# A change to a kernel

A Trainium2 kernel in raw Bass for eight cores. Each change is traced through the code before it is run; then its result is given, and at the end why.

## The inputs

From the reference program:

~~~python
kernel_name = 'mk_decoder_preln_d2_seqx_r8_a4bdd4'
~~~

The reference program's inputs, by name, type and shape, before any split over the cores:

~~~text
x: float32 [128, 64, 128]
ctx_1024: float32 [128, 64, 128]
mask_BxSxS2_ff0: float32 [128, 64, 64]
L0_attn_Wq: float32 [128, 128]
L0_attn_bq: float32 [128]
L0_attn_Wk: float32 [128, 128]
L0_attn_bk: float32 [128]
L0_attn_Wv: float32 [128, 128]
L0_attn_bv: float32 [128]
L0_attn_Wo: float32 [128, 128]
L0_attn_bo: float32 [128]
L0_attn_phase: float32 [16, 3]
L0_attn_threshold: float32 []
L0_attn_temperature: float32 []
L0_ffn_gate_w: float32 [8, 128]
L0_ffn_gate_b: float32 [8]
L0_ffn_w1: float32 [8, 256, 128]
L0_ffn_b1: float32 [8, 256]
L0_ffn_w3: float32 [8, 256, 128]
L0_ffn_b3: float32 [8, 256]
L0_ffn_w2: float32 [8, 128, 128]
L0_ffn_b2: float32 [8, 128]
L0_ffn_sw1: float32 [256, 128]
L0_ffn_sb1: float32 [256]
L0_ffn_sw3: float32 [256, 128]
L0_ffn_sb3: float32 [256]
L0_ffn_sw2: float32 [128, 128]
L0_ffn_sb2: float32 [128]
L1_attn_basis_w: float32 [64, 128]
L1_attn_core: float32 [64, 64]
L1_attn_head_residual: float32 [16, 64, 64]
L1_attn_v_w: float32 [128, 128]
L1_attn_v_b: float32 [128]
L1_attn_o_w: float32 [128, 128]
L1_attn_o_b: float32 [128]
L1_xattn_ln_g: float32 [128]
L1_xattn_ln_b: float32 [128]
L1_xattn_cln_g: float32 [128]
L1_xattn_cln_b: float32 [128]
L1_xattn_Wq: float32 [128, 1024]
L1_xattn_Wkv: float32 [128, 128]
L1_xattn_Wout: float32 [1024, 128]
L1_xattn_W1: float32 [128, 1024]
L1_xattn_W2: float32 [512, 128]
L1_ffn_w12: float32 [8, 512, 128]
L1_ffn_w3: float32 [8, 128, 256]
L1_ffn_gate_w: float32 [8, 128]
~~~

## The kernel

This version passes the check below. Parts that the changes do not touch are left out, as marked.

~~~python
import math
from contextlib import ExitStack, contextmanager
import concourse.bass as bass
from concourse import mybir
F32 = mybir.dt.float32
F32R = mybir.dt.float32r
ALU = mybir.AluOpType
ACT = mybir.ActivationFunctionType
AX = mybir.AxisListType
CORES = 8
WHOLE_BATCH, S, D = 128, 64, 128
B = WHOLE_BATCH // CORES
TOK = B * S
P = 128
TILE = 2 * S
NT = TOK // TILE
ST = 512
JT = ST // TILE
H = 16
HD = D // H
HK = H * S
# ... lines 22 to 25 left out
def apart(eng, sem):
    eng.sem_inc(sem, 1)
# ... lines 28 to 41 left out
        def sb(part, shape, dtype=F32):
            return ctx.enter_context(nc.sbuf_tensor(f"{name}_{part}", shape, dtype))
# ... lines 44 to 50 left out
def chain_of(eng, sem, steps, alone):
# ... lines 52 to 54 left out
    def then(instruction, before=False):
# ... lines 56 to 59 left out
        if before:
            apart(eng, alone)
# ... lines 62 to 67 left out
def each(ticks, fn, later=0):
    return [(tick + later, 1, lambda _, k=k: fn(k)) for k, tick in enumerate(ticks)]
# ... lines 70 to 74 left out
def layer_norm(sb, sems, name, n, twice=False):
# ... lines 76 to 78 left out
    stats_done, moments_done, inverting, shift_done, power_set, apart_dve, apart_pool = sems(*(
        f"{name}_{x}" for x in ("stats_done", "moments_done", "inverting", "shift_done", "power_set", "apart_dve", "apart_pool")))
# ... lines 81 to 84 left out
    def measure(dve, rows, i):
# ... lines 86 to 89 left out
        apart(dve, apart_dve)
# ... lines 91 to 93 left out
    def invert(pool, i):
        at = slice(i * n, (i + 1) * n)
        start, then = chain_of(pool, inverting, STEPS, apart_pool)
        start(i)
        pool.wait_ge(moments_done, i + 1)
        apart(pool, apart_pool)
# ... lines 100 to 107 left out
    def invert_first(pool):
        at = slice(0, n)
        start, then = chain_of(pool, inverting, STEPS, apart_pool)
        start(0)
        pool.wait_ge(moments_done, 1)
        apart(pool, apart_pool)
        then(pool.tensor_scalar(spread[:, at], moments[:, at, 1], 1.0, EPS, ALU.mult, ALU.add))
        then(pool.tensor_tensor(rstd[:, at], spread[:, at], power[:, :], ALU.pow))
        apart(pool, inverting)
# ... lines 117 to 121 left out
    def apply(eng, out, rows, i, done, vector=False, of=range(n)):
        eng.wait_ge(shift_done, i + 1)
        for t in (i * n + k for k in of):
# ... lines 125 to 127 left out
            else:
                last = eng.activation(out(t), rows(t), ACT.Identity, bias=shift[:, of_tile], scale=rstd[:, of_tile])
        last.then_inc(done, 1)
    return set_up, measure, invert, apply, invert_first, shift_first
def first_layer(nc, io, kept, early):
    with phase(nc, "one") as (sb, ps, sem, sems, open_block):
        HP, W = H // 2, HD + 1
        E, EX, Y, R, RING, UP_RING = 8, 9, 10, 3, 5, 6
# ... lines 136 to 139 left out
        ident, wq, wk, wv, wo = (project_w[:, n * P:(n + 1) * P] for n in range(5))
        bq, bk, bv = (project_w[:, 5 * P + n:5 * P + n + 1] for n in range(3))
        head_mask = project_w[:, 5 * P + 3:5 * P + 3 + HP]
        x, q_all, vblock, scored, e, bias = kept.x, early.q_all, early.vblock, early.scored, early.e, early.bias
        down_memory = sb("down_memory", [P, EX * D])
# ... lines 145 to 147 left out
        pt = pt_memory[:, :].rearrange("p (u k) -> p u k", k=HK)
# ... lines 149 to 162 left out
        thr, tmp = (project_w[:, 5 * P + 3 + HP + D + n:5 * P + 3 + HP + D + n + 1] for n in range(2))
        angles, turns, pair = sb("angles", [P, 2, HH]), sb("turns", [P, 2, HH]), sb("pair", [P, HH])
        inv_t, bound, least, warm = (sb(n, [P, 1]) for n in ("inv_t", "bound", "least", "warm"))
        bv_wide, brow, bo = sb("bv_wide", [P, P]), sb("brow", [P, D]), project_w[:, 5 * P + 3 + HP:5 * P + 3 + HP + D]
        r_memory = sb("r_memory", [P, 2 * ST])
# ... lines 168 to 174 stand in the diff
        up_b, down_b = sb("up_b", [P, EX, 4]), sb("down_b", [P, D])
        not_first = sb("not_first", [P, JT * E])
        xnT, xnT_high, xnT_low = kept.xnT, kept.xnT_high, kept.xnT_low
        LR = S
        core, core_t = (kept.latent_w[:, n * LR:(n + 1) * LR] for n in range(2))
        heads = kept.latent_w[:, 2 * LR:].rearrange("r (h s) -> r h s", s=LR)
        basis_t = kept.weights[:, SECOND_W[0]:sum(SECOND_W[:2])]
# ... lines 182 to 184 left out
        cw = sb("cw", [P, NT, EX])
        bank = ps("bank", [P, 8, ST])
        S_BANK, PT_BANK, O_BANK, T_BANK, Q_BANK, K_BANK = 0, 2, 4, 5, 6, 7
        Y_BANK, R_BANK = Q_BANK, K_BANK
        H_BANK, EXPERT_BANK, FRONT_BANK, C_BANK = 0, 5, 7, O_BANK
        s_ps = bank[:, S_BANK:S_BANK + 2, :].rearrange("p b t -> p (b t)")
        pt_ps = bank[:, PT_BANK:PT_BANK + 2, :].rearrange("p b t -> p (b t)")
# ... lines 192 to 198 left out
        up_in = [sem(f"up_in{g}") for g in range(EX // R)]
        step, angles_done, sines, cleared = sems("step", "angles_done", "sines", "cleared")
        warm_set, warmed, bound_ready, factors_ready, mask_done, mask_parted_high, mask_parted_low, xn_dve = sems(
            "warm_set", "warmed", "bound_ready", "factors_ready", "mask_done", "mask_parted_high", "mask_parted_low", "xn_dve")
# ... lines 203 to 215 left out
        up_high_ready, up_low_ready, h_done, first_ready, product_ready, gate_clamped, linear_clamped, gated_ready, hidden_ready, expert_done, weighed_ready, added = sems(
                "up_high_ready", "up_low_ready", "h_done", "first_ready", "product_ready", "gate_clamped", "linear_clamped",
# ... lines 218 to 222 left out
        apart_pool, apart_dve, same_set = sems("apart_pool", "apart_dve", "same_set")
# ... lines 224 to 227 left out
        scale = HD ** -0.5
        BODY, LATER, ADD_LATER = 10, 3, 4
        LOGITS = (BODY, BODY + 5)
        MIX = (BODY + 4, BODY + EX + 4)
        BY_DVE, BY_ACT, BY_POOL = (range(0, 4), range(0, 1)), (range(4, 5), range(1, 5)), (range(5, HP), range(5, HP))
        COMBINE, NEXT, ASK = 2, BODY + EX + ADD_LATER, BODY + 2 * EX
# ... lines 234 to 237 left out
        wide = lambda t: t[:, :, None].broadcast_to([P, JT, E])
        late = lambda tick, fn: ((tick, JT + 1, fn), (tick + JT + 2, NT - JT - 1, lambda k: fn(JT + 1 + k)))
        def values_of(s, c):
            copy = slice(c * S, (c + 1) * S)
            products = bank[copy, PT_BANK + s, :].rearrange("p (t g d) -> p t g d", g=HP, d=HD)
            return vblock[copy, s * B // 2:(s + 1) * B // 2, :, c * W:c * W + HD], products
        def output_of(m):
            s, ei = divmod(m, EX)
            return s * Y + ei + (ei >= BIASED)
        def outputs_with(m):
            return [output_of(m)] + ([output_of(m) + 1] if m % EX == BIASED - 1 else [])
        def expert_of(n):
            s, y = divmod(n, Y)
            return s, EX if y == BIASED else y - (y > BIASED)
# ... lines 252 to 255 left out
        def _(sp):
# ... lines 257 to 261 left out
            sp.dma_start(kept.latent_w[:, :], io["latent_w"][:, :]).then_inc(latent_in, 16)
            for dst, src in ((r_memory[:, :], io["ctxT"][:, :]), (decay[:, :], io["decay"][:, :])):
                sp.dma_start(dst, src).then_inc(ctx_in, 16)
            for dst, src in ((gate[:, :], io["gate0_T"][:, :]), (not_first[:, :], io["not_first"][:, :]),
                             (gate_b[:, :], io["gate0_b"].partition_broadcast(P)), (up_b[:, :, :], io["up0_b"][:, :, :]),
                             (down_b[0:EX, :], io["down0_b"][:, :])):
                sp.dma_start(dst, src).then_inc(moe_in, 16)
            for g in range(EX // R):
# ... lines 270 to 277 left out
            sp.dma_start(kept.weights[:, :], io["second_w"][:, :]).then_inc(next_in, 16)
        @block.gpsimd
        def _(pool):
# ... lines 281 to 284 left out
            pool.memset(vblock[:, :, :, :], 0.0).then_inc(cleared, 1)
            pool.wait_ge(cleared, 1)
            for c in range(2):
                last = pool.memset(vblock[c * S:(c + 1) * S, :, :, c * W + HD:c * W + W], 1.0)
            last.then_inc(cleared, 1)
            pool.wait_ge(cleared, 2)
# ... lines 291 to 297 stand in the diff
                apart(pool, apart_pool)
                for h in BY_POOL[s]:
                    last = pool.tensor_scalar(kblock[:, h, half(s)], k_all[:, half(s)], head_mask[:, h:h + 1], 0.0, ALU.mult, ALU.add)
                last.then_inc(spread_pool, 1)
            def bias_rows(s):
                pool.wait_ge(brow_ready, 1)
                apart(pool, apart_pool)
                pool.wait_ge(xn_ready, s + 1)
                apart(pool, apart_pool)
                if s == 0:
                    pool.wait_ge(xn_dve, 1)
                    apart(pool, apart_pool)
                rows = x[:, s * JT:(s + 1) * JT, :]
                pool.tensor_tensor(rows, rows, brow[:, None, :].broadcast_to([P, JT, D]), ALU.add).then_inc(rows_biased, 1)
            def part_rows(i):
                pool.wait_ge(front_high, i + 1)
                apart(pool, apart_pool)
                pool.wait_ge(front_ready, i + 1)
                apart(pool, apart_pool)
# ... lines 317 to 322 stand in the diff
                    wait(pool, added, n)
                    rows = x[:, (n // Y) * JT:(n // Y + 1) * JT, :]
                    pool.tensor_tensor(rows, weighed[:, n % RING], rows, ALU.add).then_inc(added, 1)
            sums = kept.sums[:, :].rearrange("p (h s) -> p h s", s=LR)
            mean, by_half = kept.mean[:, :], lambda hf: heads[:, hf * HP:(hf + 1) * HP, :]
            COMBINED = (
# ... lines 329 to 336 left out
                (lambda: pool.tensor_tensor(heads, heads, core[:, None, :].broadcast_to([P, H, LR]), ALU.add),))
# ... lines 338 to 345 left out
            spread_keys(0)
            at_ticks(pool, (6 + JT - 1, 1, lambda _: part_rows(JT - 1)), (5, NT, lambda i: expert_invert(pool, i)),
                     (2, 1, lambda _: spread_keys(1)),
                     (3, NT, lambda i: cross_invert(pool, i)), *late(6, lambda i: i == JT - 1 or part_rows(i)),
                     *each((2, 5), bias_rows), (BODY + ADD_LATER, 2 * EX - LAST, add), (NEXT, 2, lambda k: next_invert(pool, k)),
# ... lines 351 to 353 left out
        def _(pe):
            def mask_sums():
                pe.wait_ge(factors_ready, 1)
                for hf in range(2):
                    for c in range(2):
                        rows = slice(hf * S, hf * S + TERMS)
                        last = pe.matmul(s_ps[c * S:(c + 1) * S, hf * ST:(hf + 1) * ST], of_query[rows, :],
                                         factors[rows, :, :].rearrange("p h s -> p (h s)"), start=True, stop=True, tile_position=(hf * S, c * S))
                last.then_inc(mask_done, 1)
            def turn_rows(s):
# ... lines 364 to 367 left out
                for j in range(JT):
                    last = pe.transpose(bank[:, T_BANK, j * P:(j + 1) * P], xn0[:, s * JT + j, :], ident)
# ... lines 370 to 377 left out
            def project_values(s):
                for b in range(B // 2):
                    for c in range(2):
                        last = pe.matmul(bank[c * S:(c + 1) * S, PT_BANK + s, b * S:(b + 1) * S],
                                         xnT0[:, s, b * S:(b + 1) * S], by_pair(wv)[:, :, c, :], start=True, stop=True, tile_position=(0, c * S))
                last.then_inc(v_done, 1)
            def scores(i):
                if i % JT == 0:
                    s = i // JT
                    pe.wait_ge(q_ready, s + 1)
                    for spread in (spread_dve, spread_act, spread_pool):
                        pe.wait_ge(spread, s + 1)
                if i == 0:
                    pe.wait_ge(sines, 2)
                if i == 0:
                    pe.wait_ge(same_set, 1)
                wait(pe, shifted_ready, i)
                for b in range(2):
                    at = slice(i * TILE + b * S, i * TILE + (b + 1) * S)
                    for hf in range(2):
                        rows = slice(hf * S, (hf + 1) * S)
                        last = pe.matmul(s_ps[b * S:(b + 1) * S, hf * ST:(hf + 1) * ST], q_all[rows, at],
                                         kblock[rows, :, at], start=True, stop=False, tile_position=(hf * S, b * S))
                if i == 0:
# ... lines 402 to 409 stand in the diff
                    pe.matmul(bank[:, into, :], kept.same[:, :], kept.same[:, None, :].broadcast_to([P, 4, P]), start=True, stop=True)
            def busy_after_scores(_):
                pe.wait_ge(shifted_ready, NT)
                stay_busy(S_BANK, 4)
            def turn_weights(i):
# ... lines 415 to 418 left out
                for g in range(HP):
                    last = pe.transpose(pt_ps[:, g * P:(g + 1) * P], e[:, i % 2, g * P:(g + 1) * P], ident)
# ... lines 421 to 436 left out
            def turn_context(s):
# ... lines 438 to 440 left out
                for j in range(JT):
                    last = pe.transpose(bank[:, R_BANK, j * P:(j + 1) * P], r[:, s, j * P:(j + 1) * P], ident)
                last.then_inc(r_done, 1)
            def turn_outputs(i):
# ... lines 445 to 447 left out
                pe.transpose(bank[:, T_BANK, i % JT * P:(i % JT + 1) * P], ao[:, i, :], ident).then_inc(ao_done, 1)
# ... lines 449 to 454 left out
            def turn_front(i):
# ... lines 456 to 460 left out
                pe.transpose(bank[:, FRONT_BANK, i % JT * P:(i % JT + 1) * P], xn[:, i % 2, :], ident).then_inc(front_done, 1)
# ... lines 462 to 470 left out
            def turn_mix(s):
                pe.wait_ge(cw_ready, s + 1)
                for j in range(JT):
                    last = pe.transpose(bank[0:EX, C_BANK, j * P:(j + 1) * P], cw[:, s * JT + j, :], ident)
                last.then_inc(c_done, 1)
            def hidden_products(m):
                s, ei = divmod(m, EX)
# ... lines 478 to 484 left out
                for b in range(4):
                    if b % 2 == 0:
                        wait(pe, first_ready, 2 * m + b // 2 - 1)
                        wait(pe, product_ready, 2 * m + b // 2 - 1)
                    if m < 4 and b == 2:
                        stay_busy(H_BANK + b, 3)
                    product_of_parts(pe, bank[:, H_BANK + b, :], (up_high[:, ei, b, :], up_low[:, ei, b, :]),
                                     (xnT_high[:, half(s)], xnT_low[:, half(s)])).then_inc(h_done, 1)
            def outputs(m):
                for n in outputs_with(m):
# ... lines 495 to 500 left out
                    if y == EX:
# ... lines 502 to 504 left out
                    for j in range(JT):
                        at = slice(j * P, (j + 1) * P)
                        if y == EX:
                            last = pe.matmul(bank[:, EXPERT_BANK + n % 2, at], cwT[0:EX, at], down_b[0:EX, :], start=True, stop=True)
# ... lines 509 to 511 left out
            def turn_next(_):
# ... lines 513 to 515 left out
                for j in range(JT):
                    last = pe.transpose(bank[:, NEXT_BANK, j * P:(j + 1) * P], kept.xn[:, j, :], ident)
# ... lines 518 to 524 left out
            def ask(k):
                if k == 0:
                    pe.wait_ge(latent_step, LATENT_STEPS)
                    pe.wait_ge(next_keys, 1)
                    pe.wait_ge(first_ready, 4 * EX)
                    pe.wait_ge(product_ready, 4 * EX)
# ... lines 531 to 533 left out
                for hf in range(2):
                    n, at = 2 * k + hf, slice(hf * S, (hf + 1) * S)
                    for c in range(2):
                        last = pe.matmul(bank[c * S:(c + 1) * S, H_BANK + n % 4, :], heads[at, n + c * HP, :], kept.keys[at, half(0)],
                                         start=True, stop=True, tile_position=(hf * S, c * S))
                last.then_inc(ask_done, 1)
            mask_sums()
            pe.wait_ge(project_in, 16)
# ... lines 542 to 548 stand in the diff
                     (3, JT, turn_outputs), (1, NT, turn_weights), (3 + JT, JT, lambda k: turn_outputs(JT + k)),
                     (3, NT, project_outputs), (2, NT, weigh_values), *late(6, turn_front), (2, 2, turn_context),
                     *each(LOGITS[1:], lambda _: gate_logits(1)), *each(MIX, turn_mix),
                     (NEXT + 3, 1, turn_next), (NEXT + 4, 1, keys_next),
                     (BODY + LATER, 2 * EX - 1, outputs), (ASK + 1, 1, lambda _: outputs(2 * EX - 1)),
                     (ASK, 2, lambda k: [ask(2 * k + n) for n in range(2)]), (NT, BODY - NT, busy_after_scores))
            pe.wait_ge(c_ready, 2)
            stay_busy(C_BANK, 8)
        @block.vector
        def _(dve):
# ... lines 559 to 564 left out
            def reduce_angles():
# ... lines 566 to 569 left out
                then(dve.tensor_tensor(angles[:, :, :], phases, quarters[:, :, None].broadcast_to([P, 2, HH]), ALU.add))
# ... lines 571 to 577 left out
            def mask_factors():
                dve.wait_ge(sines, 1)
                then(dve.tensor_tensor(pair[:, :], angles[:, 0, :], angles[:, 1, :], ALU.mult))
                dve.tensor_tensor(factors, of_key[:, None, :].broadcast_to([P, HH, S]), pair[:, :, None].broadcast_to([P, HH, S]),
                                  ALU.mult).then_inc(factors_ready, 1)
            def temperature():
                then(dve.tensor_scalar(inv_t[:, :], tmp, 1e-6, None, ALU.add))
                then(dve.reciprocal(inv_t[:, :], inv_t[:, :]))
# ... lines 586 to 592 stand in the diff
                dve.tensor_scalar(k_all[:, half(s)], bank[:, K_BANK, :], bk, None, ALU.add).then_inc(k_ready, 1)
            def spread_keys(s):
                dve.wait_ge(k_ready, s + 1)
                for h in BY_DVE[s]:
                    last = dve.tensor_scalar(kblock[:, h, half(s)], k_all[:, half(s)], head_mask[:, h:h + 1], None, ALU.mult)
                last.then_inc(spread_dve, 1)
            def shift(i):
                dve.wait_ge(s_done, i + 1)
                dve.tensor_reduce(top[:, i % 2, :], by_head(s_ps), axis=AX.X, op=ALU.max).then_inc(topped, 1)
                dve.wait_ge(topped, i + 1)
                wait(dve, e_ready, i - 1)
                dve.tensor_tensor(by_head(scored[:, i % 2, :]), by_head(s_ps), top[:, i % 2, :, None].broadcast_to([P, H, S]), ALU.subtract)\
                    .then_inc(shifted_ready, 1)
            def normalise(i):
# ... lines 607 to 609 left out
                dve.tensor_tensor(ao[:, i, :].rearrange("p (h d) -> p h d", d=HD), o_ps[:, :, 0:HD],
                                  inv[:, i % 2, :, None].broadcast_to([P, H, HD]), ALU.mult).then_inc(out_ready, 1)
# ... lines 612 to 643 left out
            def route_pick(s):
# ... lines 645 to 649 left out
                then_route(dve.tensor_tensor(biased[:, :, :], score[:, :, :], gate_b[:, None, :].broadcast_to([P, JT, E]), ALU.add),
# ... lines 651 to 654 left out
            def route_mix(s):
                start_chain(s, PICKED)
                second = best[:, :, 1:2].broadcast_to([P, JT, E])
# ... lines 658 to 667 left out
                dve.scalar_tensor_tensor(out=cw[:, s * JT:(s + 1) * JT, 1:EX], in0=picked[:, :, :], scalar=1 / ALPHA, in1=score[:, :, :],
                                         op0=ALU.mult, op1=ALU.mult).then_inc(cw_ready, 1)
            def products(m):
                ei = m % EX
                for hf in range(2):
                    dve.wait_ge(first_ready, 2 * m + hf + 1)
# ... lines 674 to 699 left out
            def queries_next(n):
                dve.wait_ge(ask_done, n // 2 + 1)
                dve.tensor_scalar(kept.qT[:, n * ST:(n + 1) * ST], bank[:, H_BANK + n % 4, :], LR ** -0.5, None, ALU.mult).then_inc(ask_dve, 1)
# ... lines 703 to 712 left out
            dve.tensor_scalar(bqs[:, :], bq, scale, None, ALU.mult).then_inc(bias_scaled, 1)
            dve.wait_ge(x_in[1], 16)
            norm_measure(dve, row, 1)
            dve.tensor_copy(bv_wide[:, :], bv.broadcast_to([P, P])).then_inc(wide_ready, 1)
            keys(0)
            spread_keys(0)
            part_mask()
            at_ticks(dve, (3, NT, normalise), *each(LOGITS[:1], route_scores), (BODY, 2 * EX, products), (5, NT, cross), (0, NT, shift),
                     (BODY - 3, 3, lambda k: [part_up(UP_RING * k // 3 + n) for n in range(UP_RING // 3)]), (3, NT, residual),
                     (2, 1, lambda _: spread_keys(1)), (1, 1, bias_row), (0, 2, run_context),
                     *each(LOGITS[1:], lambda _: route_scores(1)), *each(LOGITS[:1], route_pick), *each(LOGITS[:1], route_mix, 1),
                     *each(LOGITS[1:], lambda _: route_pick(1), 2), *each(LOGITS[1:], lambda _: route_mix(1), 3),
                     (BODY + 3, EX - UP_RING, lambda k: part_up(UP_RING + k)),
                     (NEXT, 2, measure_next), (ASK, 1, lambda _: multiply(2 * EX - 1)), (ASK, 2, lambda k: [queries_next(HP // 2 * k + n) for n in (1, 3)]),
                     (ASK + 1, LAST, lambda k: add_last(2 * Y - LAST + k)))
        @block.scalar
        def _(act):
# ... lines 730 to 735 left out
            def normalise_front(i):
                wait(act, front_done, i - 1)
                expert_apply(act, lambda t: xn[:, t % 2, :], row, i, rows_ready)
            def evacuate_rows(s):
                act.wait_ge(t_done, s + 1)
                act.activation(xnT0[:, s, :], bank[:, T_BANK, :], ACT.Copy).then_inc(xnT_ready, 1)
# ... lines 742 to 744 left out
            def queries(s):
                act.wait_ge(bias_scaled, 1)
                act.wait_ge(q_done, s + 1)
                act.activation(q_all[:, half(s)], bank[:, Q_BANK, :], ACT.Identity, bias=bqs[:, 0:1], scale=scale).then_inc(q_ready, 1)
            def values(s):
                act.wait_ge(cleared, 2)
                act.wait_ge(v_done, s + 1)
                for c in range(2):
                    into, products = values_of(s, c)
                    last = act.activation(into, products, ACT.Copy)
                last.then_inc(values_ready, 1)
            def spread_keys(s):
                act.wait_ge(k_ready, s + 1)
                for h in BY_ACT[s]:
                    last = act.activation(kblock[:, h, half(s)], k_all[:, half(s)], ACT.Copy, scale=head_mask[:, h:h + 1])
                last.then_inc(spread_act, 1)
            def keys(s):
                act.wait_ge(k_done, s + 1)
                act.activation(k_all[:, half(s)], bank[:, K_BANK, :], ACT.Identity, bias=bk).then_inc(k_ready, 1)
            def mask_sigmoids():
                act.wait_ge(mask_done, 1)
                act.wait_ge(bound_ready, 1)
                act.activation(bias[:, :], s_ps, ACT.Sigmoid, bias=bound[:, 0:1], scale=inv_t[:, 0:1]).then_inc(sines, 1)
            def mask_logarithms():
                act.wait_ge(sines, 2)
# ... lines 770 to 776 stand in the diff
                act.activation(e[:, i % 2, :], scored[:, i % 2, :], ACT.Exp).then_inc(e_ready, 1)
            def evacuate_weights(i):
                act.wait_ge(pt_done, i + 1)
                wait(act, o_done, i - 1)
                act.activation(pt[:, i % 2, :], pt_ps, ACT.Copy).then_inc(pt_ready, 1)
            def square_context(s):
                act.wait_ge(ctx_in, 2 * 16)
                act.activation(r[:, s, :], r[:, s, :], ACT.Square).then_inc(squared, 1)
            def evacuate_context(s):
                act.wait_ge(r_done, s + 1)
                act.activation(rT[:, s * JT:(s + 1) * JT, :].rearrange("p t d -> p (t d)"), bank[:, R_BANK, :], ACT.Copy)\
                    .then_inc(rT_ready, 1)
            def evacuate_outputs(i):
                act.wait_ge(ao_done, i + 1)
                act.activation(aoT[:, tile(i)], bank[:, T_BANK, i % JT * P:(i % JT + 1) * P], ACT.Copy).then_inc(aoT_ready, 1)
            def front(i):
                act.wait_ge(front_done, i + 1)
                turned = bank[:, FRONT_BANK, i % JT * P:(i % JT + 1) * P]
                act.activation(xnT_high[:, tile(i)], turned, ACT.Copy).then_inc(front_high, 1)
                act.activation(xnT[:, tile(i)], turned, ACT.Copy).then_inc(front_ready, 1)
            def part_up(ei):
                act.wait_ge(up_in[ei // R], 16)
                act.activation(up_high[:, ei].rearrange("p b f -> p (b f)"), up[:, ei % UP_RING].rearrange("p b f -> p (b f)"), ACT.Copy)\
                    .then_inc(up_high_ready, 1)
            def route_exponentials(s):
                act.wait_ge(route, s * ROUTE + EXP_INPUT)
                act.activation(ex[:, :, :], shifted[:, :, :], ACT.Exp).then_inc(exped, 1)
            def evacuate_mix(s):
                act.wait_ge(c_done, s + 1)
                wait(act, expert_done, (s - 1) * Y + BIASED + 1)
                act.activation(cwT[0:EX, :], bank[0:EX, C_BANK, :], ACT.Copy, scale=ALPHA).then_inc(c_ready, 1)
            def body(m):
                ei = m % EX
                act.wait_ge(moe_in, 5 * 16)
                for hf in range(2):
                    act.wait_ge(h_done, 4 * m + 2 * hf + 1)
                    wait(act, product_ready, 2 * (m - R) + hf + 1)
                    act.activation(first[:, m % R, hf, :], bank[:, H_BANK + 2 * hf, :], ACT.Identity,
                                   bias=up_b[:, ei, 2 * hf:2 * hf + 1]).then_inc(first_ready, 1)
                if m:
                    gate(m - 1)
            def gate(m):
                act.wait_ge(gate_clamped, m + 1)
                wait(act, hidden_ready, m - R + 1)
                act.activation(gated[:, m % R, :], prod[:, m % R, 0, :], ACT.Silu, scale=ALPHA).then_inc(gated_ready, 1)
            def weigh(m):
                for n in outputs_with(m):
# ... lines 824 to 829 left out
                    if y in (0, EX):
                        last = act.activation(weighed[:, n % RING], product, ACT.Copy, scale=1.0 if y else 1 / ALPHA)
                    else:
                        for j in range(JT):
                            last = act.activation(weighed[:, n % RING, j, :], product[:, j, :], ACT.Copy,
                                                  scale=cw[:, s * JT + j, y:y + 1])
                    last.then_inc(weighed_ready, 1)
            def normalise_next(k):
                next_apply(act, lambda t: kept.xn[:, t, :], row, k, next_ready)
            def evacuate_next(_):
# ... lines 840 to 842 left out
                act.activation(xnT[:, half(0)], bank[:, NEXT_BANK, :], ACT.Copy).then_inc(next_rows, 1)
            def evacuate_keys(_):
                act.wait_ge(next_keys_done, 1)
                act.activation(kept.keys[:, half(0)], bank[:, NEXT_BANK, :], ACT.Copy).then_inc(next_keys, 1)
            def queries_next(n):
                act.wait_ge(ask_done, n // 2 + 1)
                act.activation(kept.qT[:, n * ST:(n + 1) * ST], bank[:, H_BANK + n % 4, :], ACT.Copy, scale=LR ** -0.5).then_inc(ask_act, 1)
# ... lines 850 to 857 left out
            mask_logarithms()
            normalise(1)
            queries(0)
            spread_keys(0)
            part_mask()
# ... lines 863 to 873 stand in the diff
    with phase(nc, "two") as (sb, ps, sem, sems, open_block):
        HP, W, KV, C, E = H // 2, HD + 1, 64, 4, 8
        RING, UP_RING, UP_GROUP = 3, 4, 2
        x, xn, xnT, xnT_high, xnT_low = kept.x, kept.xn, kept.xnT, kept.xnT_high, kept.xnT_low
        ident, basis_t, wv, wo, wkv, bo, bv, gain, offset, cgain, coffset = (
            kept.weights[:, sum(SECOND_W[:n]):sum(SECOND_W[:n + 1])] for n in range(len(SECOND_W)))
        bv_wide, brow, warm = sb("bv_wide", [P, P]), sb("brow", [P, D]), sb("warm", [P, 1])
        w_high, w_low, keys_all = kept.w_high, kept.w_low, kept.keys
        heads = kept.latent_w[:, 2 * S:].rearrange("r (h s) -> r h s", s=S)
        query_memory = kept.qT
        qT = carve(query_memory, 0, 2, HP, ST)
        first, hidden = carve(query_memory, 0, RING, 2, ST), carve(query_memory, RING * 2 * ST, RING, 2, ST)
        scored, e = (sb(n, [P, 2, HK]) for n in ("scored", "e"))
        top, total, inv = (sb(n, [P, 2, H]) for n in ("top", "total", "inv"))
        with ExitStack() as latent_only:
            early = lambda part, shape: latent_only.enter_context(nc.sbuf_tensor(f"two_{part}", shape, F32))
            vblock = early("vblock", [P, B, HP, 2 * W])
            causal, pt, wq = early("causal", [P, HK]), early("pt", [P, 2, HK]), early("wq", [P, HP, P])
# ... lines 892 to 898 left out
        mask, wout = kept.mask, sb("wout", [P, 2, HP, D])
# ... lines 900 to 913 left out
        S_BANK, PT_BANK, O_BANK, T_BANK, CONTEXT_BANK, YX_BANK, FRONT_BANK = 0, 2, 4, 5, 6, 6, 7
        FEED_BANKS, DOWN_BANK, H_BANK, EXPERT_BANK, LOGIT_BANK = (2, 4, 2, 4, 0, 0, 0, 0), (4, 0), 0, 4, (5, 6)
        s_ps, pt_ps = two_banks(S_BANK), two_banks(PT_BANK)
# ... lines 917 to 944 left out
        rows_ready, last_done, last_high, last_ready, last_low, logits_done, route, exped, cw_ready, up_high_ready, \
            up_low_ready, h_done, first_ready, hidden_ready, expert_done, added = sems(
                "rows_ready", "last_done", "last_high", "last_ready", "last_low", "logits_done", "route", "exped", "cw_ready",
                "up_high_ready", "up_low_ready", "h_done", "first_ready", "hidden_ready", "expert_done", "added")
        apart_pool, apart_dve = sems("apart_pool", "apart_dve")
# ... lines 950 to 952 left out
        WIDE, BODY, LATER = 11, 22, 2
# ... lines 954 to 957 left out
        LOGITS = (BODY + 1, BODY + 5)
# ... lines 959 to 963 left out
        wide = lambda t: t[:, :, None].broadcast_to([P, H, S])
        both_copies = [(c, slice(c * S, (c + 1) * S)) for c in range(2)]
        rows_of_half = lambda s: x[:, s * JT:(s + 1) * JT, :]
        def values_of(s, c):
            copy = slice(c * S, (c + 1) * S)
            products = bank[copy, PT_BANK + s, :].rearrange("p (t g d) -> p t g d", g=HP, d=HD)
            return vblock[copy, s * B // 2:(s + 1) * B // 2, :, c * W:c * W + HD], products
        ASK_BANKS = (5, 6, 7, 5, 6, 7, 5, 6) + (0, 1, 0, 1, 2, 3, 0, 1) + (5, 6, 7, 5, 6, 7, 5, 6)
# ... lines 972 to 974 left out
        def query_of(n):
            s, k = (n // HP + 1) % 2, n % HP
            scale, product = KV ** -0.5, bank[:, ASK_BANKS[n], :]
            if n // HP != 1:
                return qT[:, s, k, :], product, scale, ((k, half(s), slice(0, ST)),)
            pair, tokens = k // 4, ST // 2
            at = slice(pair * tokens, (pair + 1) * tokens)
            return qT[:, s, k % 4 * 2:k % 4 * 2 + 2, at], product.rearrange("p (g t) -> p g t", g=2), scale, \
# ... lines 983 to 988 left out
        def quarters(pe, i, keys):
# ... lines 990 to 1076 left out
        def _(pe):
            def stay_busy(into, count):
                for _ in range(count):
                    pe.matmul(bank[:, into, :], kept.same[:, :], kept.same[:, None, :].broadcast_to([P, 4, P]), start=True, stop=True)
# ... lines 1081 to 1162 left out
            def turn_outputs(i):
# ... lines 1164 to 1167 left out
                pe.transpose(bank[:, T_BANK, of_half(i)], ao[:, i, :], ident).then_inc(ao_done, 1)
            def project_outputs(i):
                pe.wait_ge(aoT_ready, i + 1)
                pe.matmul(bank[:, T_BANK, of_half(i)], aoT[:, tile(i)], wo, start=True, stop=True).then_inc(y_done, 1)
# ... lines 1172 to 1192 left out
            def turn_again(i):
# ... lines 1194 to 1198 left out
                pe.transpose(bank[:, FRONT_BANK, of_half(i)], xn[:, i, :], ident).then_inc(front_done, 1)
# ... lines 1200 to 1262 left out
            def turn_last(i):
# ... lines 1264 to 1268 left out
                pe.transpose(bank[:, FRONT_BANK, of_half(i)], xn[:, i, :], ident).then_inc(last_done, 1)
# ... lines 1270 to 1276 left out
            def hidden_products(m):
# ... lines 1278 to 1285 left out
                for b in range(4):
                    if b % 2 == 0:
                        wait(pe, first_ready, 2 * m + b // 2 - 1)
# ... lines 1289 to 1316 left out
        def _(dve):
# ... lines 1318 to 1322 left out
            def values(s):
                dve.wait_ge(v_done, s + 1)
                into, products = values_of(s, 0)
                dve.tensor_copy(into, products).then_inc(v_dve, 1)
            def queries(n):
                dve.wait_ge(q_done, n + 1)
                if n >= HP and n % HP < 2:
                    dve.wait_ge(s_done, n // HP * JT)
                into, products, scale, _ = query_of(n)
                dve.tensor_scalar(into, products, scale, None, ALU.mult).then_inc(q_dve, 1)
            def add_bias(i):
# ... lines 1334 to 1337 left out
                dve.tensor_tensor(scored[:, i % 2, :], s_ps, causal[:, :], ALU.add).then_inc(added_bias, 1)
                dve.wait_ge(added_bias, i + 1)
                dve.tensor_reduce(top[:, i % 2, :], by_head(scored[:, i % 2, :]), axis=AX.X, op=ALU.max).then_inc(topped, 1)
            def normalise(i):
# ... lines 1342 to 1344 left out
                dve.tensor_tensor(ao[:, i, :].rearrange("p (h d) -> p h d", d=HD), o_ps[:, :, 0:HD],
                                  inv[:, i % 2, :, None].broadcast_to([P, H, HD]), ALU.mult).then_inc(out_ready, 1)
# ... lines 1347 to 1349 left out
            def residual(i):
                dve.wait_ge(y_done, i + 1)
                dve.wait_ge(rows_biased, i // JT + 1)
                dve.tensor_tensor(row(i), bank[:, T_BANK, of_half(i)], row(i), ALU.add).then_inc(x4_ready, 1)
# ... lines 1354 to 1441 left out
            def products(m):
                for hf in range(2):
                    dve.wait_ge(first_ready, 2 * m + hf + 1)
# ... lines 1445 to 1462 left out
            dve.tensor_copy(bv_wide[:, :], bv.broadcast_to([P, P])).then_inc(wide_ready, 1)
# ... lines 1464 to 1471 left out
        def _(act):
# ... lines 1473 to 1481 left out
            def evacuate_rows(_):
                act.wait_ge(t_done, 1)
                act.activation(xnT[:, half(1)], bank[:, T_BANK, :], ACT.Copy).then_inc(row_ready, 1)
# ... lines 1485 to 1488 left out
            def keys(_):
                act.wait_ge(k_done, 1)
                act.activation(keys_all[:, half(1)], bank[:, O_BANK, :], ACT.Copy).then_inc(k_ready, 1)
            def values(s):
                act.wait_ge(v_done, s + 1)
                into, products = values_of(s, 1)
                act.activation(into, products, ACT.Copy).then_inc(v_act, 1)
            def queries(n):
                act.wait_ge(q_done, n + 1)
                if n >= HP and n % HP < 2:
                    act.wait_ge(s_done, n // HP * JT)
                into, products, scale, _ = query_of(n)
                act.activation(into, products, ACT.Copy, scale=scale).then_inc(q_act, 1)
            def exponentials(i):
# ... lines 1503 to 1505 left out
            def evacuate_weights(i):
                act.wait_ge(pt_done, i + 1)
                wait(act, o_done, i - 1)
                act.activation(pt[:, i % 2, :], pt_ps, ACT.Copy).then_inc(pt_ready, 1)
            def evacuate_outputs(i):
                act.wait_ge(ao_done, i + 1)
                act.activation(aoT[:, tile(i)], bank[:, T_BANK, of_half(i)], ACT.Copy).then_inc(aoT_ready, 1)
            def evacuate_context(s):
                act.wait_ge(c_done, s + 1)
                act.activation(cnT[:, half(s)], bank[:, CONTEXT_BANK, :], ACT.Identity, bias=coffset, scale=cgain).then_inc(c_ready, 1)
            def context_keys(s):
                act.wait_ge(kx_done, s + 1)
                act.activation(context_k[:, half(s)], bank[:, CONTEXT_BANK, :], ACT.Copy).then_inc(kx_ready, 1)
# ... lines 1519 to 1522 left out
            def front(i):
# ... lines 1524 to 1528 left out
                act.activation(xnT_high[:, tile(i)], turned, ACT.Identity, bias=offset, scale=gain).then_inc(front_high, 1)
                act.activation(xnT[:, tile(i)], turned, ACT.Identity, bias=offset, scale=gain).then_inc(front_ready, 1)
            def last_front(i):
# ... lines 1532 to 1536 left out
                act.activation(xnT_high[:, tile(i)], turned, ACT.Copy).then_inc(last_high, 1)
                act.activation(xnT[:, tile(i)], turned, ACT.Copy).then_inc(last_ready, 1)
            def part_w1(_):
                act.wait_ge(feed_in, 2 * 16)
                act.activation(w1_high[:, :], w1, ACT.Copy).then_inc(w1_high_ready, 1)
            def tangents(n):
                act.wait_ge(feed_done, 2 * n + 1)
                wait(act, feed_ready, n - 1)
                act.activation(gated[:, n % 2, :], bank[:, FEED_BANKS[n], :], ACT.Tanh, scale=0.5).then_inc(tangents_ready, 1)
# ... lines 1546 to 1551 left out
            def evacuate_wide(i):
# ... lines 1553 to 1556 left out
                act.activation(ptx[:, i % 2], pt_ps.rearrange("p (g t) -> p g t", t=TILE), ACT.Copy).then_inc(ptx_ready, 1)
            def outputs_wide(i):
# ... lines 1559 to 1562 left out
                act.activation(oT.rearrange("p g b s -> p b g s"), bank[:, O_BANK:O_BANK + 2, :].rearrange("p b (g s) -> p b g s", s=S),
                               ACT.Copy).then_inc(oT_ready, 1)
# ... lines 1565 to 1568 left out
            def route_exponentials(s):
                act.wait_ge(route, s * ROUTE + EXP_INPUT)
                act.activation(ex[:, :, :], shifted[:, :, :], ACT.Tanh, scale=0.5).then_inc(exped, 1)
            def body(m):
                for hf in range(2):
# ... lines 1574 to 1577 left out
                    act.activation(first[:, m % RING, hf, :], bank[:, H_BANK + 2 * hf, :], ACT.Silu).then_inc(first_ready, 1)
# ... lines 1579 to 1592 left out
def build(nc, io):
    io["stored_out"] = [nc.alloc_semaphore(name=f"out_stored{u}") for u in range(2)]
    with ExitStack() as whole:
        def keep(part, shape, dtype=F32):
            return whole.enter_context(nc.sbuf_tensor(f"kept_{part}", shape, dtype))
        kept, early = Buffers(), Buffers()
        kept.x, kept.xnT = keep("x", [P, NT, D]), keep("xnT", [P, TOK])
        kept.xnT_high, kept.xnT_low = (keep(n, [P, TOK], F32R) for n in ("xnT_high", "xnT_low"))
        kept.latent_w, kept.mean, kept.sums = (keep(n, [P, w]) for n, w in (("latent_w", 2 * S + H * S), ("mean", S), ("sums", H * S // 2)))
        kept.same = keep("same", [P, P], F32R)
# ... lines 1603 to 1608 left out
        kept.qT, kept.xn, kept.keys = keep("qT", [P, 2 * H // 2 * ST]), keep("xn", [P, NT, D]), keep("keys", [P, TOK])
        kept.w_high, kept.w_low = (keep(n, [P, H // 2, P], F32R) for n in ("w_high", "w_low"))
        kept.weights = keep("weights", [P, sum(SECOND_W)])
        kept.mask, _ = keep("mask", [P, NT, S]), keep("rest_of_attention", [P, S])
# ... lines 1613 to 1629 left out
    which = np.full((S, 2), -1)
# ... lines 1631 to 1698 left out
        for core in range(CORES):
# ... lines 1700 to 1705 left out
~~~

## The check

Each version is built for the chip and then run in the instruction-level simulator with its race detector on. The run must end, and the outputs must be finite and agree with the reference within bounds. A version can fail by a data race, a semaphore race, a deadlock, NaN or inf, wrong values, a read of memory that it has not written, or a refusal by the build. The simulator fills memory that was never written with NaN and refuses most reads of bytes that still belong to an earlier tile. The race detector takes semaphore waits and drains, with what follows from them, as order. Queue order serves between TensorE's matmuls and transposes, except in the row-tile case below; on another engine it does not order a compute instruction's write after an earlier compute instruction's read, whatever the distance. It also counts as data races, when nothing orders them, two engines on one PSUM bank and 32-partition quadrant, reads included; two matmuls from different row tiles of one tiling mode into one bank and quadrant; and two Pool instructions in which different Q7 cores both read or both write the same 16 partitions, the cores being counted from each operand's start partition. A wait on an engine's compute instruction covers its earlier compute instructions. Most reads of SBUF or PSUM bytes last written under another tensor's name are refused, padding included.

## Change 1, to the kernel above

~~~diff
--- before.py
+++ after.py
@@ -168,7 +168,7 @@
         r = carve(r_memory, 0, 2, ST)
         crossed, xn, cwT = carve(r_memory, 0, 2, D), carve(r_memory, 2 * D, 2, D), carve(r_memory, ST, ST)
         decay, rT = sb("decay", [P, ST]), sb("rT", [P, NT, D])
-        mask_high, mask_low = (sb(n, [P, HK], F32R) for n in ("mask_high", "mask_low"))
+        mask_parts = sb("mask_parts", [P, HK], F32R)
         up = sb("up", [P, UP_RING, 4, P])
         up_high, up_low = (sb(n, [P, EX, 4, P], F32R) for n in ("up_high", "up_low"))
         gate, gate_b = sb("gate", [P, E]), sb("gate_b", [P, E])
@@ -291,7 +291,8 @@
             pool.memset(cw[:, :, 0:1], 1 / ALPHA).then_inc(cw_set, 1)
             norm_invert_first(pool)
             pool.wait_ge(project_in, 16)
-            pool.tensor_copy(kept.same[:, :], ident).then_inc(same_set, 1)
+            pool.tensor_tensor(kept.same[:, :].rearrange("p (c s) -> p c s", s=S), ident[:, None, 0:S].broadcast_to([P, 2, S]),
+                               ident[:, None, S:P].broadcast_to([P, 2, S]), ALU.add).then_inc(same_set, 1)
             norm_invert(pool, 1)
             def spread_keys(s):
                 pool.wait_ge(k_ready, s + 1)
@@ -317,6 +318,9 @@
                 pool.tensor_tensor(xnT_low[:, tile(i)], xnT[:, tile(i)], xnT_high[:, tile(i)].bitcast(F32), ALU.subtract)\
                     .then_inc(front_low, 1)
             def add(m):
+                if m + ADD_LATER < 2 * EX:
+                    pool.wait_ge(first_ready, 2 * (m + ADD_LATER) + 1)
+                    apart(pool, apart_pool)
                 for n in outputs_with(m):
                     pool.wait_ge(weighed_ready, n + 1)
                     apart(pool, apart_pool)
@@ -402,8 +406,7 @@
                     pe.wait_ge(mask_parted_low, 1)
                 for hf in range(2):
                     columns = slice(hf * ST, (hf + 1) * ST)
-                    pe.matmul(s_ps[:, columns], kept.same[:, :], mask_high[:, columns], start=False, stop=False)
-                    last = pe.matmul(s_ps[:, columns], kept.same[:, :], mask_low[:, columns], start=False, stop=True)
+                    last = pe.matmul(s_ps[:, columns], kept.same[:, :], mask_parts[:, columns], start=False, stop=True)
                 last.then_inc(s_done, 1)
             def stay_busy(into, count):
                 for _ in range(count):
@@ -542,7 +545,9 @@
             turn_rows(0)
             project_keys(0)
             project_queries(0)
+            stay_busy(T_BANK, 3)
             turn_rows(1)
+            stay_busy(PT_BANK, 4)
             at_ticks(pe, (0, NT, scores), (0, 1, lambda _: project_keys(1)), (0, 1, lambda _: [project_values(s) for s in range(2)]),
                      (1, 1, lambda _: project_queries(1)), (1, 1, bias_row), *each(LOGITS[:1], gate_logits),
                      (BODY, 2 * EX, hidden_products), (NT, BODY - NT, busy_after_scores),
@@ -586,7 +591,7 @@
                 dve.tensor_scalar(bound[:, :], thr, inv_t[:, 0:1], -1.0, ALU.mult, ALU.mult).then_inc(bound_ready, 1)
             def part_mask():
                 dve.wait_ge(mask_parted_high, 1)
-                dve.scalar_tensor_tensor(out=mask_low[:, :], in0=bias[:, :], scalar=0.3, in1=mask_high[:, :].bitcast(F32),
+                dve.scalar_tensor_tensor(out=mask_parts[S:P, :], in0=bias[S:P, :], scalar=0.3, in1=mask_parts[S:P, :].bitcast(F32),
                                          op0=ALU.mult, op1=ALU.subtract).then_inc(mask_parted_low, 1)
             def keys(s):
                 dve.wait_ge(k_done, s + 1)
@@ -770,7 +775,7 @@
                 act.activation(bias[:, :], bias[:, :], ACT.Ln, bias=least[:, 0:1]).then_inc(sines, 1)
             def part_mask():
                 act.wait_ge(sines, 3)
-                act.activation(mask_high[:, :], bias[:, :], ACT.Copy, scale=0.3).then_inc(mask_parted_high, 1)
+                act.activation(mask_parts[:, :], bias[:, :], ACT.Copy, scale=0.3).then_inc(mask_parted_high, 1)
             def exponentials(i):
                 act.wait_ge(shifted_ready, i + 1)
                 wait(act, pt_done, i - 1)
@@ -863,11 +868,11 @@
             evacuate_rows(1)
             act.activation(warm[:, :], least[:, :], ACT.Exp)
             at_ticks(act, *each(LOGITS[:1], route_exponentials), (BODY, 2 * EX, body), (ASK, 1, lambda _: gate(2 * EX - 1)),
-                     (0, 1, lambda _: keys(1)), (0, 2, values), (1, NT, exponentials), (1, 1, lambda _: queries(1)),
-                     (3, NT, evacuate_outputs),
-                     (2, 1, lambda _: spread_keys(1)), (0, 2, square_context), (2, 2, evacuate_context), *late(6, front),
+                     (0, 1, lambda _: keys(1)), (0, 1, lambda _: [values(s) for s in range(2)]),
+                     (0, 2, square_context), (3, NT, evacuate_outputs), (1, NT, evacuate_weights), (1, 1, lambda _: queries(1)),
+                     (0, NT, exponentials), (2, 1, lambda _: spread_keys(1)), (2, 2, evacuate_context), *late(6, front),
                      (3, UP_RING, part_up), (BODY + 1, EX - UP_RING, lambda k: part_up(UP_RING + k)), (4, NT, normalise_cross),
-                     *late(5, normalise_front), (1, NT, evacuate_weights), *each(LOGITS[1:], lambda _: route_exponentials(1), 1), *each(MIX, evacuate_mix),
+                     *late(5, normalise_front), *each(LOGITS[1:], lambda _: route_exponentials(1), 1), *each(MIX, evacuate_mix),
                      (BODY + LATER, 2 * EX - 1, weigh), (ASK + 1, 1, lambda _: weigh(2 * EX - 1)), (NEXT + 1, 2, normalise_next),
                      (NEXT + 3, 1, evacuate_next), (NEXT + 4, 1, evacuate_keys), (ASK, 2, lambda k: [queries_next(HP // 2 * k + n) for n in (0, 2)]))
 def second_layer(nc, io, kept):
~~~

### Trace

1. The diff, hunk by hunk.
 - `mask_high`, `mask_low` become one `mask_parts` [P, HK] F32R.
 - Pool writes `kept.same` by a `tensor_tensor` add of two broadcast halves of `ident`, still with `same_set` +1.
 - `add(m)` on Pool gains a wait on `first_ready` with an `apart`.
 - `scores(i)` uses one mask matmul per half instead of two.
 - PE's prelude gains `stay_busy(T_BANK, 3)` (bank 5) before `turn_rows(1)` and `stay_busy(PT_BANK, 4)` (bank 2) after it.
 - DVE `part_mask` now works in place on rows 64..127 of `mask_parts`.
 - ACT `part_mask` writes all rows of `mask_parts`.
 - ACT's tick list is reordered: `exponentials` from tick 0, both `values` at tick 0, and `evacuate_weights` earlier within its tick.

2. Mask arithmetic. The new `same[p, c*64+s]` is `ident[p, s] + ident[p, 64+s]`, which is 1 exactly when s equals p mod 64. Output row c*64+s is therefore `mask_parts[s] + mask_parts[64+s]`, that is high(row s) plus low(row 64+s). Are rows s and 64+s of `bias` equal? `mask_sums` writes `s_ps[c * S:(c + 1) * S, ...]` for c = 0 and 1 from the same `of_query[rows, :]` and `factors[rows, ...]`, so the sums are equal. `bound`, `inv_t` and `least` are per-partition scalars whose sources are partly left out; `thr` and `tmp` are one value each by their role. The sum is sound on that footing.

3. In-place `part_mask`. ACT writes the high part in all 128 rows and raises `mask_parted_high`. DVE waits for that, then reads and writes rows 64..127. Both SBUF inputs start at partition 64, one quadrant, so the Trainium skill's condition on two Vector inputs in different quadrants (VectorE: DVE Perf Modes) is not met. PE waits for `mask_parted_low`, which covers ACT's write through DVE's wait. The output is F32R, so the matmul operand keeps its dtype.

4. Pool's new add. Both inputs and the output are in SBUF at partition 0, 128 rows, and the output views 2x64 columns. Each core keeps its own 16 partitions, and F32R output from F32 input was already made here by the copy. It follows `pool.wait_ge(project_in, 16)`, so `ident` is present.

5. Who reads `kept.same`, and after which wait? The printed wait is `if i == 0: pe.wait_ge(same_set, 1)` inside `scores`. `scores` runs first in `at_ticks`. The new `stay_busy(T_BANK, 3)` runs before `at_ticks`, and its matmul reads `kept.same` twice, as stationary and as moving operand. Does an earlier PE wait imply Pool's write?
 PE's order is: `mask_sums()` (waits `factors_ready`, from DVE), `pe.wait_ge(project_in, 16)` (DMA), `turn_rows(0)`, `project_keys(0)`, `project_queries(0)`, then the three matmuls.

6. Following `turn_rows(0)` backwards: it needs the normalised rows of half 0, hence `shift_done` 1, hence `inverting` from `norm_invert_first(pool)`. Pool's order is `norm_invert_first(pool)`, `pool.wait_ge(project_in, 16)`, the add into `kept.same`, `norm_invert(pool, 1)`. The increment `apart(pool, inverting)` sits before the add. A wait on a Pool compute instruction covers its earlier compute instructions, not a later one, so half 0's chain gives no order with the write.
 `project_keys(0)` and `project_queries(0)` need `xnT0` of half 0 and the weights: ACT's `evacuate_rows(0)` waits `t_done` 1, which again comes from `turn_rows(0)`. Their own lines are left out; their operands give no reason for a wait on `same_set`, and the separate wait in `scores` marks the first former use. The printed prelude between `pe.wait_ge(project_in, 16)` and the new call holds no such wait.

7. Result of step 6: PE reads 128x128 F32R of `kept.same` while Pool's write is ordered with nothing PE has seen. In simulated time Pool's write probably lands well before, since PE needs normalisation, transposes, an evacuation and two projections first. A NaN read is thus less likely than a detector report.

8. The second call, `stay_busy(PT_BANK, 4)`, comes after `turn_rows(1)`. That needs half 1 normalised, hence `norm_invert(pool, 1)`, which follows the add on Pool. This read is covered. Bank 2 is later restarted by `project_values` with `start=True` on the same engine.

9. Bank 5 in the first call: could ACT still be reading it in `evacuate_rows(0)`? `project_keys(0)` consumes `xnT0`, the product of that read, so PE is past it. `turn_rows(1)` then overwrites the bank in PE order.

10. `add(m)`: at tick 14, `add(0)` waits `first_ready` 9, body(4)'s first half, which ACT runs first in tick 14 apart from route work. ACT's last `weigh` before it is `weigh(0)`. In general `weigh(m)` at tick 13+m, with a ring of 5, needs at most `add(m-4)`, which needs body(m), already issued at tick 10+m. In tick 14 `part_rows(7)` precedes `add`. At the last gated trip, m = 13, the wait is for 35 of 36 increments. No cycle appears.

11. ACT reorder: `exponentials(0)` at tick 0 waits `shifted_ready` 1 from DVE's `shift(0)`, which follows `scores(0)`. `values(1)` needs `v_done` 2, from PE tick 0. At tick 1 `evacuate_weights(0)` needs `turn_weights(0)`, which needs `e_ready` 1 from tick 0. `queries(1)` behind it needs only `q_done` 2, issued by PE before. At tick 3 `evacuate_outputs(0)` needs DVE's `normalise(0)`, fed by `pt_ready` 1 from tick 1. This closes without a cycle.

12. Weighing: the one fault found is the unordered read of `kept.same` by `stay_busy(T_BANK, 3)` against Pool's write, present in the dependency graph on every schedule. An unwritten read would require Pool to lag behind a long chain and ranks second. The forecast is a data race report.

Verdict before the run: it fails with a data race (chance of passing: 5 in 100).

### Result

The version failed with a data race.

~~~text
RaceCondition: Single-core race (core 0)
READ(kept_same) without proper synchronization with prior op WRITE(kept_same) which is Pool instruction #16, but this READ is only synchronized with Pool instructions through #15.
Prior Instruction I-102 :  PL TensorTensor wait:S[one_project_in]>=16 out=[dt.float32r@kept_same_set:[[128, 128], [1, 128]]] in=[dt.float32@one_project_w_set:[[781, 128], [0, 2], [1, 64]], dt.float32@one_project_w_set+64:[[781, 128], [0, 2], [1, 64]]] op=AluOpType.add  update:S[one_same_set]++1
Current Instruction I-439 :  PE Matmult out=[dt.float32@one_bank_set+2560:[[4096, 128], [1, 512]]] in=[dt.float32r@kept_same_set:[[128, 128], [0, 4], [1, 128]], dt.float32r@kept_same_set:[[128, 128], [1, 128]]] start_tensor_calc=True stop_tensor_calc=True tile_size=(128, 128) tile_position=(0, 0) 
~~~

## Trying a fix

Steps 5 to 7 found this fault: PE Matmult I-439 from `stay_busy(T_BANK, 3)` reads `kept_same`, written by Pool's add I-102, instruction #16, while PE is ordered only through #15. A repair can put a wait on `same_set` before that call.

~~~diff
--- before.py
+++ after.py
@@ -546,4 +546,5 @@
             project_keys(0)
             project_queries(0)
+            pe.wait_ge(same_set, 1)
             stay_busy(T_BANK, 3)
             turn_rows(1)
~~~

The wait orders both operands of every later PE read of `kept.same` after Pool's add, whose own completion raises `same_set`. Pool reaches that add after work that PE's first half already needs and after `project_in`, so no cycle is likely. The later wait in `scores` becomes redundant but harmless. The remaining risk is a hidden fault in left-out lines, such as the waits before bank 5 is overwritten, or the doubled mask sum; the printed order gives no sign of either. Chance of passing: 87 in 100.

The patched version passed the check.

The run confirms that the race is gone and that the mask, `add` wait and ACT reorder pass beside it, though none was tested alone; the patched version was not run on a chip. The patch cures the fault by ordering the filler's read after its write. PE may now wait for Pool before the filler, but no part of the change is lost. The same wait right after `pe.wait_ge(project_in, 16)` should also order the read, but that version was not run.

## Why change 1 failed

The check takes order from semaphore waits and drains, and a wait on an engine's compute instruction covers its earlier compute instructions, never a later one. Before the change the first printed use of `kept.same` on PE came after the wait in `scores`, so that wait protected every printed read.

On a chip (not run) the race is real, but its product is discarded: `turn_rows(1)` rewrites all 4 × 128 columns of that bank before any printed read. The mask matmuls kept their wait in the failing version. Only the checker objects.

The trace in hindsight. Steps 5 and 6 decided it, and both hold. Step 6 rested partly on left-out lines of the projections and of `turn_rows`; the message settles that they hold no wait reaching Pool's add. The pass of the patched version, which keeps the mask, the `add` wait and the ACT reorder, settles the doubts of steps 2, 3, 10 and 11 in the simulator only.

To carry over. When a filler or warm-up matmul is inserted earlier on PE, check every operand it reads against the waits already passed at that point, since a wait for one instruction of another engine does not cover that engine's later writes.
